# A change to a kernel

A Trainium2 kernel in raw Bass. Each change is traced through the code before it is run; then its result is given, and at the end why.

## The inputs

From the reference program:

~~~python
kernel_name = 'mk_gps_d1_gnn_r8_2e20fa'
~~~

The reference program's inputs, by name, type and shape:

~~~text
x: float32 [12500, 256]
src: int32 [212500]
dst: int32 [212500]
edge_weight: float32 [212500]
L0_gnn_W1: float32 [256, 256]
L0_gnn_b1: float32 [256]
L0_gnn_W2: float32 [256, 256]
L0_gnn_b2: float32 [256]
L0_gnn_eps: float32 [1]
L0_mix_w_qkv: float32 [768, 256, 5]
L0_mix_bn_gamma: float32 [768]
L0_mix_bn_beta: float32 [768]
L0_mix_w_dw: float32 [768, 1, 5]
L0_mix_w_pw: float32 [768, 32, 1]
L0_mix_w_res: float32 [256, 512, 1]
L0_mix_b_res: float32 [256]
L0_ffn_attention_mask: float32 [8, 1, 1, 512]
L0_ffn_wr: float32 [256, 1]
L0_ffn_br: float32 [1]
L0_ffn_w1: float32 [256, 1024]
L0_ffn_b1: float32 [1024]
L0_ffn_w2: float32 [1024, 256]
L0_ffn_b2: float32 [256]
~~~

## The kernel

This version passes the check below. Parts that the changes do not touch are left out, as marked.

~~~python
from contextlib import ExitStack
import numpy as np
import concourse.bass as bass
from concourse import mybir
ALU = mybir.AluOpType
ACT = mybir.ActivationFunctionType
F32 = mybir.dt.float32
I32 = mybir.dt.int32
BF16 = mybir.dt.bfloat16
AX_X = mybir.AxisListType.X
P = 128
D = 256
C = 2
# ... lines 14 to 18 left out
WINDOWS = 4
G = 7
LN_EPS = 1e-5
# ... lines 22 to 27 left out
class Link:
    def __init__(self, eng, sem, per, i):
        self.eng, self.sem, self.per, self.n, self.i = eng, sem, per, 0, i
    def __call__(self, ins):
        self.n += 1
        ins.then_inc(self.sem, 1)
        self.eng.wait_ge(self.sem, self.i * self.per + self.n)
    def close(self):
        assert self.n == self.per, (self.n, self.per)
def build(nc, a, out):
    x, dst, edges = a["x"], a["dst"], a["edges"]
    N, E = x.shape[0], a["n_edges"]
    NT = -(-N // P)
    NS = NT // 2
    LAST = N - (NT - 1) * P
# ... lines 43 to 48 left out
    TOP = N // 2 - 1
# ... lines 50 to 52 left out
    with ExitStack() as ctx:
        def sb(name, shape, dt=F32):
            return ctx.enter_context(nc.sbuf_tensor(name, shape, dt))
        def psum(name, shape, dt=F32):
            return ctx.enter_context(nc.psum_tensor(name, shape, dt))
        def sem(name):
            return ctx.enter_context(nc.semaphore(name))
# ... lines 60 to 66 stand in the diff
        h0T = resident[:, :].rearrange("p (c n) -> p c n", c=C)
        window = [sb(f"window{b}", [P, SLOTS, 3], I32) for b in range(WINDOWS)]
        window_dst = [sb(f"window_dst{b}", [P, SLOTS]) for b in range(WINDOWS)]
        msg = [sb(f"msg{s}", [P, D]) for s in range(RING)]
        sel = [sb(f"sel{s}", [P, P]) for s in range(RING)]
        rem_msg = sb("rem_msg", [P, D])
        rem_sel = sb("rem_sel", [P, P])
        rem_edges = sb("rem_edges", [P, 3], I32)
        rem_dst = sb("rem_dst", [P, 1])
        bounds = sb("bounds", [1, 2 * NT], I32)
        ident = sb("ident", [P, P])
        zeros = sb("zeros", [P, P])
        ones = sb("ones", [P, P])
        below = sb("below", [P, P])
        iota = sb("iota", [P, P])
        tile_col = sb("tile_col", [P, NT])
        wqkvT = sb("wqkvT", [P, C, QC * P])
        mixW = sb("mixW", [P, QC, P])
        wresT = sb("wresT", [P, 4, D])
        w1T = sb("w1T", [P, C, D])
        w2T = sb("w2T", [P, C, D])
        b2_row = sb("b2_row", [P, D])
        bres_row = sb("bres_row", [P, D])
        wr_row = sb("wr_row", [P, D])
        cols = sb("cols", [P, 64])
        b1_col, br_col, eps_col, eps1_col = cols[:, 0:2], cols[:, 2:3], cols[:, 3:4], cols[:, 4:5]
        gam, bet, wdw = cols[:, 8:14], cols[:, 14:20], cols[:, 20:26]
# ... lines 94 to 99 stand in the diff
            n = 1
            for s in shape:
                n *= s
            v = base[:, at:at + n]
            if len(shape) == 2:
                v = v.rearrange("p (a b) -> p a b", b=shape[1])
            if len(shape) == 3:
                v = v.rearrange("p (a b c) -> p a b c", b=shape[1], c=shape[2])
            return v
        banks = [psum(f"bank{b}", [P, 512]) for b in range(5)]
        qkv = psum("qkv", [P, 3, 2, 2, P])
        agg = banks[3:5]
# ... lines 112 to 133 left out
        def tables_load(pool):
# ... lines 135 to 143 left out
            for k in range(2):
                nc.gpsimd.indirect_dma_start(
                    out=border[k][:NT].bitcast(I32), out_offset=None, in_=dst.rearrange("(r j) -> r j", j=P),
                    in_offset=bass.IndirectOffsetOnAxis(ap=lohi_i[:NT, k:k + 1], axis=0)
# ... lines 148 to 248 left out
        def tables_tensor(pe):
            pe.wait_ge(h0T_ready, 4 * G)
            pe.wait_ge(ends_ready, 1)
            for k in range(2):
                nc.tensor.transpose(banks[k][0:EC, 0:P], ends[:, k, :], ident[:, :]).then_inc(ends_turned, 1)
# ... lines 254 to 261 left out
        xlast_clear, s0_ready = sem("xlast_clear"), sem("s0_ready")
        xn_ready, xn_stored = sem("xn_ready"), [sem(f"xn_stored{h}") for h in range(2)]
        ln_in, ln_out, h0_ready = sem("ln_in"), sem("ln_out"), sem("h0_ready")
        h0_turned, h0T_ready, gram_used = sem("h0_turned"), sem("h0T_ready"), sem("gram_used")
# ... lines 266 to 275 left out
        def norm_cols(h):
            pair = [view(st[h], 56 + 16 * q, 2, 8)[:, :, 0:G] for q in range(3)]
            return pair + [st[h][:, 104 + 8 * q:104 + 8 * q + G] for q in range(4)]
        def newton(v, link, y, x_, t):
            link(v.tensor_tensor(t, y, y, ALU.mult))
            link(v.scalar_tensor_tensor(t, t, -0.5, x_, ALU.mult, ALU.mult))
            link(v.scalar_tensor_tensor(y, t, 1.5, y, ALU.add, ALU.mult))
# ... lines 283 to 288 left out
        def norm_sync(sp):
            def load(g, h):
                sp.dma_start(xb[h], node_rows(x, g * G, G)).then_inc(x_landed[h], 16)
            def store(g, h):
                sp.dma_start(node_rows(xn_dram, g * G, G), xnb[h]).then_inc(xn_stored[h], 16)
            load(0, 0)
            load(1, 1)
            with sp.Fori(0, NG // 2 - 2) as u:
                for h in range(2):
                    sp.wait_ge(xn_ready, u * 2 + (h + 1))
                    load(u * 2 + (h + 2), h)
                    store(u * 2 + h, h)
            sp.wait_ge(xn_ready, NG - 3)
            load(NG - 2, 0)
            store(NG - 4, 0)
            sp.wait_ge(xn_ready, NG - 2)
            sp.dma_start(xb[1][:, 0:G - 1], node_rows(x, (NG - 1) * G, G - 1)).then_inc(x_landed[1], 16)
            sp.wait_ge(xlast_clear, 1)
            sp.dma_start(xb[1][0:LAST, G - 1], x[(NT - 1) * P:N, :]).then_inc(x_landed[1], 16)
            store(NG - 3, 1)
            for h in range(2):
                sp.wait_ge(xn_ready, NG - 1 + h)
                store(NG - 2 + h, h)
        stats_ready = sem("stats_ready")
        def norm_vector(dve, stats_turn):
            v = nc.vector
            def step(g, h, landed, before):
                link = Link(dve, norm_link, NORM_LINKS, g)
                stats = view(st[h], 0, G, 6)
                mv = view(st[h], 42, G, 2)
                var, y, t, num, den, ln, s0 = norm_cols(h)
                dve.wait_ge(x_landed[h], landed)
                for k in range(G - 1):
                    v.bn_stats(stats[:, k], xb[h][:, k])
                v.bn_stats(stats[:, G - 1], xb[h][:, G - 1]).then_inc(stats_ready, 1)
                if isinstance(g, int):
                    dve.wait_ge(stats_ready, g + 1)
                else:
                    counted(dve, stats_ready, stats_turn)
# ... lines 328 to 333 stand in the diff
                newton(v, link, y, var, t)
                if before is not None:
                    dve.wait_ge(xn_stored[h], before * 16)
                    dve.wait_ge(h0_ready, before * (2 * G) + (h - 1) * G)
                for k in range(G):
                    ins = v.tensor_scalar(xnb[h][:, k], xb[h][:, k], mv[:, k, 0:1], y[:, 0, k:k + 1],
                                          ALU.subtract, ALU.mult)
# ... lines 341 to 346 stand in the diff
                link(v.tensor_scalar(den, num, -1.0, 1.0, ALU.mult, ALU.add))
                link(v.reciprocal(den, den))
# ... lines 349 to 354 stand in the diff
            step(2, 0, 32, 1)
# ... lines 356 to 368 left out
        def norm_scalar(act):
            turned = act.alloc_register("turned")
            act.reg_mov(turned, 1)
            load_ln_exp(act)
            def rsqrt_table(g, h):
# ... lines 374 to 377 left out
                nc.scalar.activation(y, t, ACT.Exp, scale=-0.5).then_inc(rsqrt_seed, 1)
                link.close()
            def log(g, h):
                num, den, ln, s0 = norm_cols(h)[3:]
                act.wait_ge(ln_in, g + 1)
                nc.scalar.activation(ln, num, ACT.Ln).then_inc(ln_out, 1)
            def scale(g, h, k):
                s0 = norm_cols(h)[6]
                if k == 0:
                    act.wait_ge(s0_ready, g + 1)
                    if not (isinstance(g, int) and g < 2):
                        act.wait_ge(gram_used, g * G - G)
                nc.scalar.activation(hb[h][:, k], xnb[h][:, k], ACT.Copy, scale=s0[:, k:k + 1]).then_inc(h0_ready, 1)
# ... lines 391 to 397 left out
            def step(g, h):
                rsqrt_table(g + 1, 1 - h)
                for k in range(G):
                    copy(g, k)
                    if k == 2:
                        log(g + 1, 1 - h)
                    if k >= G - 3:
                        for m in range(2 * (k - (G - 3)), 2 * (k - (G - 3)) + 2):
                            scale(g + 1, 1 - h, m)
                scale(g + 1, 1 - h, G - 1)
# ... lines 408 to 422 left out
            def step(g, h, first):
                for k in range(G):
                    pe.wait_ge(h0_ready, g * G + (k + 1))
                    if not first:
                        pe.wait_ge(h0T_ready, g * G + (k + 1 - G))
                    for c in range(C):
                        ins = nc.tensor.transpose(turn_bank[k][:, c * P:(c + 1) * P], hb[h][:, k, c * P:(c + 1) * P],
                                                  ident[:, :])
                    ins.then_inc(h0_turned, 1)
                    for c in range(C):
                        ins = nc.tensor.matmul(gram[:, c * D:(c + 1) * D], hb[h][:, k, c * P:(c + 1) * P], hb[h][:, k],
                                               start=False, stop=False, skip_group_check=True)
                    ins.then_inc(gram_used, 1)
# ... lines 436 to 445 left out
        gsb = view(work, 0, C, D)
        gw = view(work, 512, C, QC * P)
        bn_t = view(work, 2048 + 64, 64)
        gram_read, gw_done, gw_read, stat_done, bn_ready = (
            sem("gram_read"), sem("gw_done"), sem("gw_read"), sem("stat_done"), sem("bn_ready"))
        bn_link, bn_var_ready, bn_seed = sem("bn_link"), sem("bn_var_ready"), sem("bn_seed")
        bn_y = bn_t[:, 32:38]
        def bn_scalar(act):
            link = Link(act, act_bn_link, 1, 0)
            act.wait_ge(bn_var_ready, 1)
            link(nc.scalar.activation(bn_t[:, 40:46], bn_t[:, 16:22], ACT.Ln))
            nc.scalar.activation(bn_y, bn_t[:, 40:46], ACT.Exp, scale=-0.5).then_inc(bn_seed, 1)
        act_bn_link = sem("act_bn_link")
        gw_banks = [[banks[0][:, :], banks[1][:, 0:D]], [banks[2][:, :], banks[3][:, 0:D]]]
        def bn_vector(dve):
            v = nc.vector
            link = Link(dve, bn_link, 10, 0)
            mean, hm, t1, t2 = bn_t[:, 0:2], bn_t[:, 8:14], bn_t[:, 16:22], bn_t[:, 24:30]
            for h in range(2):
                dve.wait_ge(xn_stored[h], 16 * (NG // 2))
# ... lines 466 to 471 stand in the diff
                            ).then_inc(gram_read, 1)
# ... lines 473 to 475 left out
            v.tensor_scalar(eps1_col, eps_col, 1.0, None, ALU.add)
            dve.wait_ge(gw_done, 1)
            for c in range(C):
                v.tensor_tensor(gw[:, c, 0:512], gw_banks[c][0], wqkvT[:, c, 0:512], ALU.mult)
                ins = v.tensor_tensor(gw[:, c, 512:768], gw_banks[c][1], wqkvT[:, c, 512:768], ALU.mult)
# ... lines 481 to 486 stand in the diff
            v.tensor_copy(t1, t1).then_inc(bn_var_ready, 1)
            dve.wait_ge(bn_seed, 1)
            newton(v, link, bn_y, t1, t2)
            link(v.tensor_tensor(bn_a, bn_y, gam, ALU.mult))
            link(v.tensor_tensor(t2, hm, bn_a, ALU.mult))
            v.tensor_tensor(bn_b, bet, t2, ALU.subtract).then_inc(bn_ready, 1)
            link.close()
        def bn_tensor(pe):
# ... lines 495 to 497 left out
            for c in range(C):
                for part, (o, n) in enumerate(((0, 512), (512, 256))):
                    for b in range(C):
                        ins = nc.tensor.matmul(gw_banks[c][part], gsb[:, b, c * P:(c + 1) * P], wqkvT[:, b, o:o + n],
                                               start=(b == 0), stop=(b == C - 1))
            ins.then_inc(gw_done, 1)
            pe.wait_ge(gw_read, 1)
            for q in range(QC):
                for c in range(C):
                    nc.tensor.matmul(banks[4][:, q:q + 1], gw[:, c, q * P:(q + 1) * P], ones[:, 0:1],
                                     start=(c == 0), stop=(c == C - 1))
                for c in range(C):
# ... lines 510 to 517 stand in the diff
        v_raw = view(work, 3584, 512)
        rq = view(work, 9408, 512)
        om = view(work, 4096, 512)
        outT = view(work, 4608, 4, P)
        ft = [view(work, 5120 + D * h, D) for h in range(2)]
        sup = [view(work, 5632 + D * h, D) for h in range(2)]
        supT = view(work, 6144, C, 2 * P)
# ... lines 525 to 531 stand in the diff
        sq_ft = [view(work, 8832 + P * h, P).bitcast(BF16) for h in range(2)]
        mix_s = [view(work, 9216 + 64 * h, 64) for h in range(2)]
# ... lines 534 to 538 left out
        s_t = [m[:, 8:10] for m in mix_s]
        n3_y = [m[:, 10:11] for m in mix_s]
# ... lines 541 to 548 stand in the diff
        slot_used = sem("slot_used")
        msg_landed = [sem(f"msg_landed{q}") for q in range(RING)]
# ... lines 551 to 561 left out
        s_seed, var2_ready, var2_seed = sem("s_seed"), sem("var2_ready"), sem("var2_seed")
        act_mix_link, act_tail_link = sem("act_mix_link"), sem("act_tail_link")
# ... lines 564 to 573 stand in the diff
        DVE_AT = dict(scale=(4, 9), out=(7, 12), c=(10, 20), ft=(17, 31), sup=(20, 0), n4=0,
                      f=2, combine=(9, 10), rstd=20, tail_out=(20, 27), stage=(2, 20))
        def after(eng, s, v):
            if not (isinstance(v, int) and v <= 0):
                eng.wait_ge(s, v)
# ... lines 579 to 595 stand in the diff
                sp.dma_start(window[t % WINDOWS][:, :, :].rearrange("p k c -> p (k c)"),
                             edges[bass.ds(first * 3, 3 * WIN)].rearrange("(p n) -> p n", p=P)
                             ).then_inc(window_landed[t % WINDOWS], 16)
# ... lines 599 to 623 stand in the diff
                pool.wait_ge(xn_stored[h], 16 * (NG // 2))
# ... lines 625 to 628 left out
            def rem_chunk(t):
                counted(pool, rem_used, rem)
                at_ = pool.snap(rem_at, min_val=0, max_val=3 * E)
                pool.dma_start(rem_edges[:, :], edges[bass.ds(at_, 3 * P)].rearrange("(p n) -> p n", p=P)
# ... lines 633 to 636 left out
                nc.gpsimd.indirect_dma_start(out=rem_msg[:, :], out_offset=None, in_=xn_dram[:, :],
                                             in_offset=bass.IndirectOffsetOnAxis(ap=rem_edges[:, 0:1], axis=0)
# ... lines 639 to 646 left out
            for t in range(NT):
                pool.wait_ge(window_landed[t % WINDOWS], 16 * (t // WINDOWS + 1))
                for k in range(SLOTS):
                    q = (t * SLOTS + k) % RING
                    pool.wait_ge(slot_used, t * SLOTS + k + 1)
                    nc.gpsimd.indirect_dma_start(
                        out=msg[q][:, :], out_offset=None, in_=xn_dram[:, :],
                        in_offset=bass.IndirectOffsetOnAxis(ap=window[t % WINDOWS][:, k, 0:1], axis=0)
# ... lines 655 to 662 left out
        def main_scalar(act):
# ... lines 664 to 670 left out
            def mix_s_seed(i, h, link):
                act.wait_ge(nsq_ready, i * 2 + (h + 1))
                link(s.activation(s_t[h], nsq[h], ACT.Ln, bias=tiny_col))
                s.activation(s_y[h], s_t[h], ACT.Exp, scale=-0.5).then_inc(s_seed, 1)
            def mix_v(i, h, link):
# ... lines 676 to 681 left out
                s.activation(vs, v_in, ACT.Identity, scale=s_col[h], bias=att_eps_col).then_inc(vs_ready, 1)
# ... lines 683 to 685 left out
            def mix_n3(i, h, link):
# ... lines 687 to 689 left out
                s.activation(n3_y[h], n3_t[h], ACT.Exp, scale=-0.5).then_inc(n3_ready, 1)
            def mix_outT(i, h):
                act.wait_ge(om_turned, i * 2 + (h + 1))
                after(act, ft_done, i * 2 + h)
                s.activation(outT.rearrange("p c n -> p (c n)"), banks[OUT_BANK[h]][:, :], ACT.Copy
# ... lines 695 to 698 left out
            def mix_n4_seed(i, link):
                link(mix_n4(i, 1))
                link(s.activation(n4_t, n4sq, ACT.Ln, bias=tiny_col))
                s.activation(n4_y, n4_t, ACT.Exp, scale=-0.5).then_inc(n4_ready, 1)
            def mix_exp(i):
                act.wait_ge(n4c_ready, i + 1)
                s.activation(e4, n4, ACT.Exp, scale=-2.0).then_inc(th_ready, 1)
# ... lines 706 to 717 stand in the diff
                for c in range(C):
                    ins = s.activation(gT[:, c], banks[W1_BANK][:, c * D:(c + 1) * D], ACT.Relu, bias=b1_col[:, c:c + 1])
                ins.then_inc(g1_ready, 1)
            def mix_h2(i, q):
                after(act, s2_done, i * 2)
                act.wait_ge(h1_done, i * 3 + (q + 1))
                for e in range(2):
                    k = 2 * q + e
                    ins = s.activation(h2T[:, k], banks[H1_BANK[q]][:, e * D:(e + 1) * D], ACT.Relu,
                                       scale=bn_a[:, k:k + 1], bias=bn_b[:, k:k + 1])
                ins.then_inc(h2_ready, 1)
            def step(i, j):
                mix = Link(act, act_mix_link, 10, i)
                tail = Link(act, act_tail_link, 3, j)
                if j is not None:
                    mix_n4_seed(j, tail)
                    tail_supT(j, 0)
                    tail_supT(j, 1)
                    mix_exp(j)
                mix_norms(i, 0)
                mix_s_seed(i, 0, mix)
                if j is not None:
                    tail_g1(j)
                mix_v(i, 0, mix)
                mix_norms(i, 1)
                mix_s_seed(i, 1, mix)
                mix_n3(i, 0, mix)
                mix_outT(i, 0)
                mix_v(i, 1, mix)
                if j is not None:
                    tail_var_seed(j, tail)
                    tail.close()
                mix_n4(i, 0)
                last = isinstance(i, int) and i == NS - 1
                if not last:
                    mix_h2(i + 1, 0)
                    mix_h2(i + 1, 1)
                mix_n3(i, 1, mix)
                mix_outT(i, 1)
                mix.close()
# ... lines 758 to 763 stand in the diff
            step(1, 0)
# ... lines 765 to 767 left out
            tail = Link(act, act_tail_link, 3, NS - 1)
# ... lines 769 to 776 left out
        def main_vector(dve, stats_turn):
# ... lines 778 to 820 left out
            def mix_n4(i, link):
                dve.wait_ge(n4_ready, i + 1)
                newton(v, link, n4_y, n4sq, n4_t)
                v.tensor_tensor(n4, n4sq, n4_y, ALU.mult).then_inc(n4c_ready, 1)
            def mix_f(i, link):
# ... lines 826 to 828 left out
                link(v.reciprocal(n4_t, n4_t))
                link(v.tensor_tensor(e4, e4, n4_t, ALU.mult))
# ... lines 831 to 844 stand in the diff
                if isinstance(j, int):
# ... lines 846 to 863 stand in the diff
                mix = Link(dve, mix_link, MIX_LINKS, i)
                tail = Link(dve, tail_link, TAIL_LINKS, j)
                last = isinstance(i, int) and i == NS - 1
                for k in range(STEP_SLOTS):
# ... lines 868 to 875 left out
                    if j is not None:
                        if k == DVE_AT["sup"][1]:
# ... lines 878 to 931 left out
        def main_tensor(pe):
            te = nc.tensor
# ... lines 934 to 979 left out
            def mix_outT(i, j, h):
# ... lines 981 to 985 left out
                for c in range(4):
                    ins = te.transpose(banks[OUT_BANK[h]][:, c * P:(c + 1) * P], om[:, c * P:(c + 1) * P],
                                       ident[:, :])
                ins.then_inc(om_turned, 1)
            def mix_ft(i, j, h):
                pe.wait_ge(outT_ready, i * 2 + (h + 1))
                if h == 0 and j is not None:
                    pe.wait_ge(w2_read, j * 2 + 1)
                if h == 1:
                    if isinstance(i, int) and i == NS - 1:
                        pe.wait_ge(w2_read, j * 2 + 2)
                    else:
                        pe.wait_ge(h2_ready, i * 3 + 4)
                for c in range(4):
# ... lines 1000 to 1008 stand in the diff
            def tail_w1(j):
# ... lines 1010 to 1014 left out
                for m in range(C):
                    for c in range(C):
                        ins = te.matmul(banks[W1_BANK][:, m * D:(m + 1) * D], w1T[:, c, m * P:(m + 1) * P], supT[:, c],
                                        start=(c == 0), stop=(c == C - 1))
                ins.then_inc(w1_done, 1)
            def tail_w2(j, h):
                pe.wait_ge(g1_ready, j + 1)
                for c in range(C):
# ... lines 1023 to 1026 left out
            def step(i, j):
                for k in range(STEP_SLOTS):
                    edge(i, k)
                    if k % SLOTS == SLOTS - 1:
                        end_tile(i, k // SLOTS)
                    if j is not None:
                        for h in range(2):
                            if k == PE_AT["supT"][h]:
                                tail_supT(j, h)
                        if k == PE_AT["w1"]:
                            tail_w1(j)
                        for h in range(2):
                            if k == PE_AT["w2"][h]:
                                tail_w2(j, h)
                    for h in range(2):
                        if k == PE_AT["qkv"][h]:
                            mix_qkv(i, h)
                        if k == PE_AT["outT"][h]:
                            mix_outT(i, j, h)
                        if k == PE_AT["ft"][h]:
                            mix_ft(i, j, h)
                    for q in range(3):
                        if k == PE_AT["h1"][q] and not (isinstance(i, int) and i == NS - 1):
                            mix_h1(i + 1, q)
            pe.wait_ge(bounds_landed, 16)
# ... lines 1052 to 1057 stand in the diff
            step(1, 0)
            for i in range(2, NS - 1):
# ... lines 1060 to 1077 left out
        reach = view(resident, 17200, TRIES, NT)
# ... lines 1079 to 1083 left out
        hot_r = [view(resident, 14400 + G * P * q, G, P) for q in range(2)]
        hot_q = [view(resident, 14400 + 2 * G * P + G * QW * q, G, QW) for q in range(2)]
# ... lines 1086 to 1088 left out
        cnt_ready, tot_done, bit_link, route_link = sem("cnt_ready"), sem("tot_done"), sem("bit_link"), sem("route_link")
# ... lines 1090 to 1095 stand in the diff
            return nc.gpsimd.affine_select(out=dst_ap, in_=src_ap, compare_op=ALU.is_ge, fill=LOWEST, base=N - 1,
                                           pattern=[[-P, NT]], channel_multiplier=-1)
        def route_pool(pool):
# ... lines 1099 to 1101 left out
            nc.gpsimd.iota(p_col, [[0, 1]], base=0, channel_multiplier=1, allow_small_or_imprecise_dtypes=True
                           ).then_inc(route_consts, 1)
            pool.wait_ge(out_ready, 2 * NS)
# ... lines 1105 to 1107 left out
        def ranks(v, link, counts):
            link(v.tensor_copy(pre, counts[:, 0:NT]))
            link(v.tensor_tensor_scan(incl, ones[:, 0:NT], counts[:, P:P + NT], 0.0, ALU.mult, ALU.add))
            link(v.tensor_tensor(pre, pre, incl, ALU.add))
# ... lines 1112 to 1118 stand in the diff
            v.tensor_reduce(cnt, flag, AX_X, ALU.add).then_inc(cnt_ready, 1)
# ... lines 1120 to 1124 left out
            v.tensor_scalar(kcol, cge, float(2 * TOP - N - 1), float(N - TOP + 1), ALU.mult, ALU.add)
# ... lines 1126 to 1128 left out
            def search(turn, first, n):
                step = Link(dve, bit_link, 5, turn)
                values, low = bits[:, bass.ds(first, n)], bits_f[:, bass.ds(first, 1)]
# ... lines 1132 to 1135 left out
                dve.wait_ge(tot_done, turn + 2)
# ... lines 1137 to 1139 left out
                dve.wait_ge(inc_ready, turn + 1)
# ... lines 1141 to 1177 left out
        def route_tensor(pe):
            te = nc.tensor
            pe.wait_ge(cnt_ready, 1)
            pe.wait_ge(w2_read, 2 * NS)
            te.matmul(banks[0][:, 0:1], ones[:, :], cnt, start=True, stop=True).then_inc(tot_done, 1)
            pe.wait_ge(cnt_ready, 2)
            te.matmul(banks[0][:, 0:1], ones[:, :], cnts[:, 0:1], start=True, stop=True).then_inc(tot_done, 1)
            with pe.Fori(0, ROUNDS) as b:
                pe.wait_ge(cnt_ready, b + 3)
                te.matmul(banks[0][:, 0:TRIES], ones[:, :], cnts, start=True, stop=True).then_inc(tot_done, 1)
# ... lines 1188 to 1190 left out
            te.matmul(banks[1][:, P:P + NT], ones[:, :], eq, start=True, stop=True).then_inc(prefix_done, 1)
            pe.wait_ge(sel_set, 1)
            te.matmul(banks[2][:, 0:NT], below[:, :], selm, start=True, stop=True)
            te.matmul(banks[2][:, P:P + NT], ones[:, :], selm, start=True, stop=True).then_inc(prefix2_done, 1)
# ... lines 1195 to 1208 left out
        fw1 = view(resident, 2048, C, HID)
        fw2 = view(resident, 4096, HC, D)
        fb2_row = at(6144, D)
        fb1 = at(6400, HC)
        pairs = [[view(resident, 6912 + 1024 * f + 512 * j, 2, D) for j in range(2)] for f in range(2)]
        xT = [view(resident, 8960 + 512 * f, C, 2 * P) for f in range(2)]
        hT = view(resident, 9984, HC, 2 * P)
        y_row = [[at(at_ + D * j, D) for j in range(2)] for at_ in (12032, 13856)]
        o_row = [[at(12544 + 512 * f + D * j, D) for j in range(2)] for f in range(2)]
        gather_id = [at(13568 + 2 * f, 2).bitcast(I32) for f in range(2)]
# ... lines 1219 to 1224 stand in the diff
            sem("x_turned"), sem("xT_ready"), sem("hid_done"), sem("hid_read"), sem("y_done"), sem("y_read"),
# ... lines 1226 to 1237 left out
        def ffn_pool(pool):
# ... lines 1239 to 1241 left out
            def gather(g, f):
                if isinstance(g, int):
                    pool.wait_ge(ids_staged, g + 1)
                else:
# ... lines 1246 to 1252 stand in the diff
                if isinstance(g, int):
# ... lines 1254 to 1256 left out
            def scatter(f, tiles=2, n=P):
                for j in range(tiles):
# ... lines 1259 to 1267 stand in the diff
            with pool.Fori(0, (GN - 3) // 2) as u:
# ... lines 1269 to 1281 left out
        def ffn_scalar(act):
            s = nc.scalar
            def turned(g, f):
                act.wait_ge(x_turned, g + 1)
                after(act, hid_done, g * 4 - 4)
                s.activation(xT[f].rearrange("p c n -> p (c n)"), banks[0][:, :], ACT.Copy).then_inc(xT_ready, 1)
# ... lines 1288 to 1297 left out
            turned(0, 0)
            for g in range(2):
                hidden(g)
                turned(g + 1, 1 - g)
            with act.Fori(1, GN // 2) as u:
                for f in range(2):
                    hidden(u * 2 + f)
                    turned(u * 2 + (f + 1), 1 - f)
            hidden(GN - 1)
        def ffn_vector(dve):
            v = nc.vector
# ... lines 1309 to 1316 stand in the diff
                v.tensor_scalar(w_sel[f], w_sel[f], br_col, None, ALU.add).then_inc(w_ready, 1)
            def result(g, f):
                dve.wait_ge(y_done, g + 1)
                dve.wait_ge(w_ready, g + 1)
# ... lines 1321 to 1326 left out
                v.tensor_copy(scatter_id[f], ids[:, bass.ds(g * 2, 2)])
                for j in range(2):
                    ins = v.scalar_tensor_tensor(o_row[f][j], y_row[f][j], w_sel[f][:, j:j + 1], pairs[f][j][:, 0],
# ... lines 1330 to 1344 left out
            group(GN - 3, 0)
# ... lines 1346 to 1356 stand in the diff
                        ins = te.transpose(banks[0][:, (c * 2 + j) * P:(c * 2 + j + 1) * P],
                                           pairs[f][j][:, 1, c * P:(c + 1) * P], ident[:, :])
                ins.then_inc(x_turned, 1)
            def hidden(g, f):
                pe.wait_ge(xT_ready, g + 1)
                for q in range(4):
                    after(pe, hid_read, g * 4 + (q - 3))
                    for e in range(2):
                        k = 2 * q + e
                        for c in range(C):
                            ins = te.matmul(hid_banks[q][:, e * D:(e + 1) * D], fw1[:, c, k * P:(k + 1) * P], xT[f][:, c],
                                            start=(c == 0), stop=(c == C - 1))
# ... lines 1369 to 1474 left out
~~~

## The check

Each version is built for the chip and then run in the instruction-level simulator with its race detector on. The run must end, and the outputs must be finite and agree with the reference within bounds. A version can fail by a data race, a semaphore race, a deadlock, NaN or inf, wrong values, a read of memory that it has not written, or a refusal by the build. The simulator fills memory that was never written with NaN and refuses most reads of bytes that still belong to an earlier tile.

## Change 1, to the kernel above

~~~diff
--- before.py
+++ after.py
@@ -60,7 +60,7 @@
         def dram(name, shape, dt=F32):
             return nc.dram_tensor(name, shape, dt, kind="Internal").ap()
         xn_dram = dram("xn_dram", (NT * P, D))
-        pair_dram = dram("pair_dram", (NT * P, 2 * D))
+        token_dram = dram("token_dram", (NT * P, 2))
         tile_ends_dram = dram("tile_ends_dram", (2, EC, P))
         bounds_dram = dram("bounds_dram", (NT, 2), I32)
         resident = sb("resident", [P, C * NT * P])
@@ -94,6 +94,12 @@
         bn_a, bn_b = cols[:, 26:32], cols[:, 32:38]
         att_eps_col, tiny_col = cols[:, 38:39], cols[:, 39:40]
         h0_sums = sb("h0_sums", [P, C, NT])
+        node_mean = sb("node_mean", [P, NT])
+        node_std = sb("node_std", [P, NT])
+        node_inv = sb("node_inv", [P, NT])
+        out_mv = sb("out_mv", [P, NT, 2])
+        out_y = sb("out_y", [P, NT])
+        token = sb("token", [P, NT, 2])
         route_w = sb("route_w", [P, NT])
         work = sb("work", [P, 11072])
         def view(base, at, *shape):
@@ -328,6 +334,7 @@
                 for k in range(G - 1):
                     v.bn_aggr(mv[:, k], stats[:, k])
                 link(v.bn_aggr(mv[:, G - 1], stats[:, G - 1]))
+                v.tensor_copy(node_mean[:, bass.ds(g * G, G)], mv[:, :, 0])
                 v.tensor_scalar(var[:, 0], mv[:, :, 1], LN_EPS, None, ALU.add)
                 v.tensor_scalar(var[:, 1], mv[:, :, 1], TINY, None, ALU.add).then_inc(var_ready, 1)
                 dve.wait_ge(rsqrt_seed, g + 1)
@@ -341,6 +348,7 @@
                 ins.then_inc(xn_ready, 1)
                 v.tensor_tensor(t[:, 0], var[:, 1], y[:, 1], ALU.mult)
                 link(v.tensor_tensor(t[:, 1], var[:, 0], y[:, 0], ALU.mult))
+                v.tensor_copy(node_std[:, bass.ds(g * G, G)], t[:, 1])
                 v.scalar_tensor_tensor(num, t[:, 0], float(D) ** 0.5, y[:, 0], ALU.mult, ALU.mult)
                 link(v.scalar_tensor_tensor(s0, t[:, 1], float(D) ** -0.5, y[:, 1], ALU.mult, ALU.mult))
                 link(v.tensor_scalar(num, num, 1e-15, BALL, ALU.max, ALU.min))
@@ -349,6 +357,8 @@
                 v.scalar_tensor_tensor(num, num, 1.0, den, ALU.add, ALU.mult).then_inc(ln_in, 1)
                 dve.wait_ge(ln_out, g + 1)
                 v.scalar_tensor_tensor(s0, ln, 0.5, s0, ALU.mult, ALU.mult).then_inc(s0_ready, 1)
+                dve.wait_ge(s0_ready, g + 1)
+                v.tensor_copy(node_inv[:, bass.ds(g * G, G)], s0)
                 link.close()
             step(0, 0, 16, None)
             step(1, 1, 16, None)
@@ -466,6 +476,7 @@
             dve.wait_ge(h0T_ready, NT)
             dve.wait_ge(gram_used, NT)
             link(v.tensor_reduce(mean, h0_sums[:, :, :], AX_X, ALU.add))
+            v.tensor_scalar(node_inv[:, :], node_inv[:, :], 1e-30, None, ALU.max)
             v.tensor_scalar(mean, mean, 1.0 / N, None, ALU.mult)
             dve.wait_ge(gram_done, 1)
             v.tensor_scalar(gsb[:, :, :], gram.rearrange("p (c d) -> p c d", c=C), 1.0 / N, None, ALU.mult
@@ -481,6 +492,7 @@
             ins.then_inc(gw_read, 1)
             dve.wait_ge(stat_done, 1)
             link(v.tensor_copy(hm, banks[4][:, 8:8 + QC]))
+            v.reciprocal(node_inv[:, :], node_inv[:, :])
             link(v.tensor_tensor(t1, hm, hm, ALU.mult))
             link(v.tensor_tensor(t1, banks[4][:, 0:QC], t1, ALU.subtract))
             link(v.tensor_scalar(t1, t1, 0.0, LN_EPS, ALU.max, ALU.add))
@@ -510,8 +522,7 @@
                     ins = nc.tensor.matmul(banks[4][:, 8 + q:9 + q], wqkvT[:, c, q * P:(q + 1) * P],
                                            bn_t[:, c:c + 1], start=(c == 0), stop=(c == C - 1))
             ins.then_inc(stat_done, 1)
-        xin = [view(work, D * h, D) for h in range(2)]
-        xnin = [view(work, 512 + D * h, D) for h in range(2)]
+        xn_row = [[view(work, 512 * turn + D * h, D) for h in range(2)] for turn in range(2)]
         h2T = view(work, 1024, QC, 2 * P)
         rk = view(work, 2560, 512)
         vs = view(work, 3072, 512)
@@ -525,7 +536,8 @@
         gT = view(work, 6656, C, 2 * P)
         u_row = view(work, 7168, D)
         x2b = [view(work, 7424 + D * h, D) for h in range(2)]
-        pair = [view(work, 7936, 2, D), view(work, 10176, 2, D)]
+        base = view(work, 7936, 2, D)
+        x3 = view(work, 10176, 2, D)
         sq_ts = view(work, 8448, QC * P).bitcast(BF16)
         sq_t = view(work, 10688, QC * P // 2).bitcast(BF16).rearrange("p (k c) -> p k c", c=P)
         sq_om = view(work, 8448, D).bitcast(BF16)
@@ -541,8 +553,11 @@
         n3_t = [m[:, 11:12] for m in mix_s]
         pair_s = view(work, 9344, 64)
         n4sq, n4_y, n4_t, n4, e4, f4 = (pair_s[:, 2 * q:2 * q + 2] for q in range(6))
-        tail_mv = view(pair_s, 16, 2, 2)
-        tail_var, tail_y, tail_t, tail_acc = (pair_s[:, 20 + 2 * q:22 + 2 * q] for q in range(4))
+        tail_var, tail_t, tail_acc = (pair_s[:, 20 + 2 * q:22 + 2 * q] for q in range(3))
+        def tail_mv(j):
+            return out_mv[:, 2 * j:2 * j + 2]
+        def tail_y(j):
+            return out_y[:, 2 * j:2 * j + 2]
         f_col = [f4[:, h:h + 1] for h in range(2)]
         tail_stats = [pair_s[:, 32 + 6 * h:38 + 6 * h] for h in range(2)]
         sumk = [m[:, 16:32] for m in mix_s]
@@ -564,10 +579,8 @@
         sup_ready, sup_turned, supT_ready = sem("sup_ready"), sem("sup_turned"), sem("supT_ready")
         w1_done, g1_ready, w2_done, w2_read = sem("w1_done"), sem("g1_ready"), sem("w2_done"), sem("w2_read")
         out_ready = sem("out_ready")
-        xin_landed = [sem(f"xin_landed{h}") for h in range(2)]
-        xnin_landed = [sem(f"xnin_landed{h}") for h in range(2)]
-        pair_stored = [sem(f"pair_stored{h}") for h in range(2)]
-        base_stored = [sem(f"base_stored{h}") for h in range(2)]
+        first_turned, row_ready = sem("first_turned"), sem("row_ready")
+        base_stored = sem("base_stored")
         mix_link, tail_link = sem("mix_link"), sem("tail_link")
         H1_BANK, OUT_BANK, FT_BANK, SUP_BANK, W1_BANK, W2_BANK = (1, 0, 0), (0, 2), (2, 1), (2, 1), 0, (2, 1)
         PE_AT = dict(supT=(0, 1), qkv=(1, 8), w1=4, w2=(7, 7), outT=(9, 26), ft=(15, 28), h1=(15, 21, 34))
@@ -579,17 +592,14 @@
         def row_range(t, first, n):
             return t[bass.ds(first, n), :] if not isinstance(first, int) else t[first:first + n, :]
         def main_sync(sp):
-            def load_xn(i, h):
-                after(sp, sup_ready, i * 2 + (h - 1))
-                sp.dma_start(xnin[h], row_range(xn_dram, i * (2 * P) + h * P, P)).then_inc(xnin_landed[h], 16)
-            def load_x(j, h, n=P):
-                after(sp, out_ready, j * 2)
-                sp.dma_start(xin[h][:n], row_range(x, j * (2 * P) + h * P, n)).then_inc(xin_landed[h], 16)
-            def store(j, h, n=P):
-                sp.wait_ge(out_ready, j * 2 + (h + 1))
-                sp.dma_start(row_range(pair_dram, j * (2 * P) + h * P, P), pair[h].rearrange("p a d -> p (a d)")
-                             ).then_inc(pair_stored[h], 16)
-                sp.dma_start(row_range(out, j * (2 * P) + h * P, n), pair[h][:n, 0]).then_inc(base_stored[h], 16)
+            def store(j):
+                sp.wait_ge(out_ready, 2 * j + 2)
+                if j < NS - 1:
+                    sp.dma_start(out[2 * j * P:2 * (j + 1) * P].rearrange("(t p) d -> p t d", p=P), base
+                                 ).then_inc(base_stored, 16)
+                else:
+                    sp.dma_start(out[(NT - 2) * P:(NT - 1) * P], base[:, 0]).then_inc(base_stored, 16)
+                    sp.dma_start(out[(NT - 1) * P:N], base[:LAST, 1]).then_inc(base_stored, 16)
             def load_window(t):
                 first = sp.value_load(bounds[0:1, 2 * t:2 * t + 1], min_val=0, max_val=ET * P)
                 after(sp, slot_used, RING + (t - WINDOWS + 1) * SLOTS)
@@ -599,25 +609,14 @@
             sp.wait_ge(bounds_landed, 16)
             for t in range(4):
                 load_window(t)
-            sp.wait_ge(bn_ready, 1)
-            load_xn(0, 0)
-            load_xn(0, 1)
-            def step(i):
-                load_xn(i, 0)
-                load_x(i - 1, 0)
-                load_xn(i, 1)
-                load_x(i - 1, 1)
+            for i in range(1, NS):
                 if i + 1 < NS:
                     load_window(2 * i + 2)
                     load_window(2 * i + 3)
-                store(i - 1, 0)
-                store(i - 1, 1)
-            for i in range(1, NS):
-                step(i)
-            load_x(NS - 1, 0)
-            load_x(NS - 1, 1, LAST)
-            store(NS - 1, 0)
-            store(NS - 1, 1, LAST)
+                store(i - 1)
+            store(NS - 1)
+            sp.wait_ge(token_ready, 1)
+            sp.dma_start(token_dram.rearrange("(t p) k -> p t k", p=P), token[:, :, :]).then_inc(token_stored, 16)
         def main_pool(pool):
             pool.wait_ge(bounds_landed, 16)
             for h in range(2):
@@ -706,12 +705,17 @@
             def tail_var_seed(j, link):
                 act.wait_ge(var2_ready, j + 1)
                 link(s.activation(tail_t, tail_var, ACT.Ln))
-                s.activation(tail_y, tail_t, ACT.Exp, scale=-0.5).then_inc(var2_seed, 1)
+                s.activation(tail_y(j), tail_t, ACT.Exp, scale=-0.5).then_inc(var2_seed, 1)
+            def take_row(i, h, turned):
+                s.activation(xn_row[i % 2][h], turned, ACT.Copy, scale=node_inv[:, 2 * i + h:2 * i + h + 1]
+                             ).then_inc(row_ready, 1)
             def tail_supT(j, h):
                 act.wait_ge(sup_turned, j * 2 + (h + 1))
                 after(act, w1_done, j)
                 s.activation(supT[:, :, h * P:(h + 1) * P], banks[SUP_BANK[h]][:, 0:D].rearrange("p (c n) -> p c n", c=C),
                              ACT.Copy).then_inc(supT_ready, 1)
+                if j + 1 < NS:
+                    take_row(j + 1, h, banks[SUP_BANK[h]][:, D:2 * D])
             def tail_g1(j):
                 act.wait_ge(w1_done, j + 1)
                 after(act, w2_done, j * 2)
@@ -758,6 +762,9 @@
                 if not last:
                     mix_h2(i + 1, 2)
             act.wait_ge(bn_ready, 1)
+            act.wait_ge(first_turned, 1)
+            for h in range(2):
+                take_row(0, h, banks[2][:, h * D:(h + 1) * D])
             for q in range(3):
                 mix_h2(0, q)
             step(0, None)
@@ -831,14 +838,15 @@
                 link(v.scalar_tensor_tensor(f4, e4, BALL, n4_y, ALU.min, ALU.mult))
             def take_sup(i, h):
                 dve.wait_ge(agg_done, i * 2 + (h + 1))
-                dve.wait_ge(xnin_landed[h], i * 16 + 16)
+                dve.wait_ge(row_ready, i * 2 + (h + 1))
                 after(dve, sup_turned, i * 2 + (h - 1))
-                v.scalar_tensor_tensor(sup[h], xnin[h], eps1_col, agg[h][:, 0:D], ALU.mult, ALU.add
+                v.scalar_tensor_tensor(sup[h], xn_row[i % 2][h], eps1_col, agg[h][:, 0:D], ALU.mult, ALU.add
                                        ).then_inc(sup_ready, 1)
             def combine(j, h, link):
                 dve.wait_ge(w2_done, j * 2 + (h + 1))
-                dve.wait_ge(xin_landed[h], j * 16 + 16)
-                v.tensor_tensor(u_row, xin[h], banks[W2_BANK[h]][:, 0:D], ALU.add).then_inc(w2_read, 1)
+                t = 2 * j + h
+                v.scalar_tensor_tensor(u_row, xn_row[j % 2][h], node_std[:, t:t + 1], banks[W2_BANK[h]][:, 0:D],
+                                       ALU.mult, ALU.add).then_inc(w2_read, 1)
                 dve.wait_ge(w2_read, j * 2 + (h + 1))
                 link(v.scalar_tensor_tensor(x2b[h], ft[h], f_col[h], u_row, ALU.mult, ALU.add))
                 v.bn_stats(tail_stats[h], x2b[h]).then_inc(stats_ready, 1)
@@ -846,18 +854,18 @@
                     dve.wait_ge(stats_ready, NG + 2 * j + h + 1)
                 else:
                     counted(dve, stats_ready, stats_turn)
-                link(v.bn_aggr(tail_mv[:, h], tail_stats[h]))
+                link(v.bn_aggr(tail_mv(j)[:, h], tail_stats[h]))
             def tail_variance(j):
-                v.tensor_scalar(tail_var, tail_mv[:, :, 1], LN_EPS, None, ALU.add).then_inc(var2_ready, 1)
+                v.tensor_scalar(tail_var, tail_mv(j)[:, :, 1], LN_EPS, None, ALU.add).then_inc(var2_ready, 1)
             def tail_rstd(j, link):
                 dve.wait_ge(var2_seed, j + 1)
-                newton(v, link, tail_y, tail_var, tail_t)
+                newton(v, link, tail_y(j), tail_var, tail_t)
             def tail_out(j, h, link):
-                after(dve, pair_stored[h], j * 16)
-                after(dve, base_stored[h], j * 16)
-                link(v.tensor_scalar(pair[h][:, 1], x2b[h], tail_mv[:, h, 0:1], tail_y[:, h:h + 1], ALU.subtract, ALU.mult))
-                v.tensor_tensor_reduce(u_row, pair[h][:, 1], wr_row[:, :], 1.0, 0.0, ALU.mult, ALU.add, tail_acc[:, h:h + 1])
-                link(v.tensor_tensor(pair[h][:, 0], x2b[h], pair[h][:, 1], ALU.add))
+                after(dve, base_stored, j * 16)
+                t = 2 * j + h
+                link(v.tensor_scalar(x3[:, h], x2b[h], out_mv[:, t, 0:1], out_y[:, t:t + 1], ALU.subtract, ALU.mult))
+                v.tensor_tensor_reduce(u_row, x3[:, h], wr_row[:, :], 1.0, 0.0, ALU.mult, ALU.add, tail_acc[:, h:h + 1])
+                link(v.scalar_tensor_tensor(base[:, h], x2b[h], node_mean[:, t:t + 1], x3[:, h], ALU.add, ALU.add))
                 v.tensor_scalar(route_w[:, bass.ds(j * 2 + h, 1)], tail_acc[:, h:h + 1], br_col, None, ALU.add
                                 ).then_inc(out_ready, 1)
             def step(i, j):
@@ -1000,9 +1008,16 @@
                     ins = te.matmul(banks[FT_BANK[h]][:, 0:D], outT[:, c], wresT[:, c],
                                     start=(c == 0), stop=(c == 3))
                 ins.then_inc(ft_done, 1)
+            def turn_row(i, h, to):
+                t = 2 * i + h
+                for c in range(C):
+                    ins = te.transpose(to[:, c * P:(c + 1) * P], h0T[:, c, t * P:(t + 1) * P], ident[:, :])
+                return ins
             def tail_supT(j, h):
                 pe.wait_ge(sup_ready, j * 2 + (h + 1))
                 pe.wait_ge(ft_read if h else outT_ready, j * 2 + 2)
+                if j + 1 < NS:
+                    turn_row(j + 1, h, banks[SUP_BANK[h]][:, D:2 * D])
                 for c in range(C):
                     ins = te.transpose(banks[SUP_BANK[h]][:, c * P:(c + 1) * P], sup[h][:, c * P:(c + 1) * P], ident[:, :])
                 ins.then_inc(sup_turned, 1)
@@ -1052,6 +1067,8 @@
             pe.wait_ge(bn_ready, 1)
             te.matmul(agg[0][:, 0:1], zeros[:, :], zeros[:, 0:1], start=True, stop=True).then_inc(slot_used, RING)
             te.matmul(agg[0][:, 0:1], zeros[:, :], zeros[:, 0:1], start=True, stop=True).then_inc(rem_used, 1)
+            turn_row(0, 0, banks[2][:, 0:D])
+            turn_row(0, 1, banks[2][:, D:2 * D]).then_inc(first_turned, 1)
             for q in range(3):
                 mix_h1(0, q)
             step(0, None)
@@ -1090,6 +1107,7 @@
         mask_ready, prefix_done, sel_set, prefix2_done = (
             sem("mask_ready"), sem("prefix_done"), sem("sel_set"), sem("prefix2_done"))
         inc_ready = sem("inc_ready")
+        token_ready, token_stored = sem("token_ready"), sem("token_stored")
         hot_link = sem("hot_link")
         hot_ready, hot_used, ids_done, ids_ready = sem("hot_ready"), sem("hot_used"), sem("ids_done"), sem("ids_ready")
         def only_nodes(pool, dst_ap, src_ap):
@@ -1112,7 +1130,11 @@
             link(v.tensor_tensor(pre, pre, counts[:, P:P + NT], ALU.subtract))
         def route_vector(dve):
             v = nc.vector
-            link = Link(dve, route_link, 20, 0)
+            link = Link(dve, route_link, 22, 0)
+            link(v.tensor_scalar(token[:, :, 1], out_y[:, :], 1.0, None, ALU.add))
+            link(v.reciprocal(token[:, :, 1], token[:, :, 1]))
+            v.tensor_tensor(token[:, :, 0], out_mv[:, :, 0], node_mean[:, :], ALU.add)
+            v.tensor_tensor(token[:, :, 1], token[:, :, 1], out_y[:, :], ALU.mult).then_inc(token_ready, 1)
             dve.wait_ge(wm_ready, 1)
             dve.wait_ge(route_consts, 1)
             link(v.tensor_scalar(flag, wm, 0.0, None, ALU.is_ge))
@@ -1219,6 +1241,7 @@
         scatter_id = [at(13572 + 2 * f, 2).bitcast(I32) for f in range(2)]
         w_sel = [at(13576 + 2 * f, 2) for f in range(2)]
         w_dump = at(13600, D)
+        sel_mk = [view(resident, 13856 + 512 + 4 * f, 2, 2) for f in range(2)]
         ffn_params = sem("ffn_params")
         ids_staged, pair_landed = sem("ids_staged"), [sem(f"pair_landed{f}") for f in range(2)]
         x_turned, xT_ready, hid_done, hid_read, y_done, y_read, y_ready = (
@@ -1246,7 +1269,11 @@
                     counted(pool, ids_staged, stage)
                 for j in range(2):
                     nc.gpsimd.indirect_dma_start(
-                        out=pairs[f][j].rearrange("p a d -> p (a d)"), out_offset=None, in_=pair_dram[:, :],
+                        out=pairs[f][j][:, 0], out_offset=None, in_=out[:, :],
+                        in_offset=bass.IndirectOffsetOnAxis(ap=gather_id[f][:, j:j + 1], axis=0)
+                    ).then_inc(pair_landed[f], 16)
+                    nc.gpsimd.indirect_dma_start(
+                        out=sel_mk[f][:, j], out_offset=None, in_=token_dram[:, :],
                         in_offset=bass.IndirectOffsetOnAxis(ap=gather_id[f][:, j:j + 1], axis=0)
                     ).then_inc(pair_landed[f], 16)
             def finished(g):
@@ -1259,9 +1286,8 @@
                     nc.gpsimd.indirect_dma_start(
                         out=out[:, :], out_offset=bass.IndirectOffsetOnAxis(ap=scatter_id[f][:n, j:j + 1], axis=0),
                         in_=o_row[f][j][:n], in_offset=None).then_inc(scattered[f], 16)
-            for h in range(2):
-                pool.wait_ge(pair_stored[h], 16 * NS)
-                pool.wait_ge(base_stored[h], 16 * NS)
+            pool.wait_ge(base_stored, 16 * NS + 16)
+            pool.wait_ge(token_stored, 16)
             gather(0, 0)
             gather(1, 1)
             pool.reg_mov(stage, 3)
@@ -1309,8 +1335,13 @@
             def stage(g, f):
                 v.tensor_copy(gather_id[f], ids[:, bass.ds(g * 2, 2)]).then_inc(ids_staged, 1)
             def weigh(g, f):
-                dve.wait_ge(pair_landed[f], g * 16 + (32 - 16 * f))
+                dve.wait_ge(pair_landed[f], g * 32 + (64 - 32 * f))
                 link = Link(dve, w_link, 2, g)
+                for j in range(2):
+                    ins = v.tensor_scalar(pairs[f][j][:, 1], pairs[f][j][:, 0], sel_mk[f][:, j, 0:1], sel_mk[f][:, j, 1:2],
+                                          ALU.subtract, ALU.mult)
+                ins.then_inc(normed, 1)
+                dve.wait_ge(normed, g + 1)
                 for j in range(2):
                     link(v.tensor_tensor_reduce(w_dump, pairs[f][j][:, 1], wr_row[:, :], 1.0, 0.0, ALU.mult, ALU.add,
                                                 w_sel[f][:, j:j + 1]))
@@ -1346,11 +1377,11 @@
             weigh(GN - 1, 0)
             result(GN - 2, 1)
             result(GN - 1, 0)
-        w_ready = sem("w_ready")
+        w_ready, normed = sem("w_ready"), sem("normed")
         def ffn_tensor(pe):
             te = nc.tensor
             def turn(g, f):
-                pe.wait_ge(pair_landed[f], g * 16 + (32 - 16 * f))
+                pe.wait_ge(normed, g + 1)
                 after(pe, xT_ready, g)
                 for c in range(C):
                     for j in range(2):
~~~

### Trace

**Step 1, the hunks.**
- `pair_dram` becomes `token_dram` (NT*P, 2).
- New SBUF: `node_mean`, `node_std`, `node_inv`, `out_y` [P, NT]; `out_mv`, `token` [P, NT, 2].
- Norm step: three `tensor_copy` into columns g*G..g*G+6.
- bn: max, then reciprocal, in place on `node_inv`.
- `xin`/`xnin` become `xn_row[2][2]` over work 0..1024; `pair` becomes `base` (7936) and `x3` (10176).
- `tail_mv`, `tail_y` move to per-node columns.
- Semaphores: `first_turned`, `row_ready`, one `base_stored`; the load semaphores go.
- Sync: no row loads, one store per pair, a token store.
- Scalar: `take_row`. Vector: `take_sup`, `combine`, `tail_out`.
- Tensor: `turn_row` into columns 256..511 of banks 2 and 1; the first pair fills bank 2.
- Route: `token`, Link of 22. FFN: `sel_mk`, two gathers per j, `normed`.

**Step 2, norm copies.** `node_mean` reads `mv` after `link(v.bn_aggr(mv[:, G - 1], ...))`, so `mv` is complete. `node_std` reads `t[:, 1]` after its link; `t[:, 1]` = var[:,0]*y[:,0] = sqrt(var+eps), matching `xnb`, which used `y[:, 0]`. `node_inv` reads `s0` after `dve.wait_ge(s0_ready, g + 1)`. None uses `link`, so NORM_LINKS still agrees. For g=0 the columns are 0..6, for g=1 7..13, and for NG-1 the last seven. The next writer of these temporaries is step g+2: the scalar engine's write of `t` waits on a var_ready that follows the copies on the Vector queue.

**Step 3, is `node_inv` read before its last copy lands?** In bn, `link(v.tensor_reduce(mean, ...))` is issued after that copy and its completion is awaited before the max. The reciprocal follows `link(v.tensor_copy(hm, ...))`, issued after the max. Scalar reads only after `act.wait_ge(bn_ready, 1)`, raised by a later Vector instruction. The Trainium skill's VectorE page warns that the drain does not make a same-engine read safe; here a semaphore stands between each pair.

**Step 4, padding rows.** Could 0 times infinity arise? `ALU.max` with 1e-30 makes the reciprocal at most 1e30. A cleared padding row has mean 0, so xn = 0, h0 = 0 and the row is 0 times at most 1e30 = 0. Finite.

**Step 5, the first rows.** `turn_row(0, 0..1)` fills bank 2 after bn_ready. Bank 2 was `gw_banks[1][0]`, read by Vector before `gw_read`, hence before bn_ready. Scalar waits `first_turned`, copies to `xn_row[0]` (work 0..511, formerly `gsb`, whose matmuls ended before `stat_done`). The next writer of bank 2 is `mix_ft(0, None, 0)` at k=15, which waits `outT_ready` 1, raised by Scalar after both `take_row(0, ...)`. The bank is quiet.

**Step 6, later rows in PSUM.** `tail_supT(j, 0)` at k=0 of step j+1 writes bank 2, upper half. Its former tenant is `mix_outT(j, ., 1)`, read out by `outT_ready` 2j+2, which is awaited. `tail_supT(j, 1)` writes bank 1 upper; its tenant is `h1` q=0 of pair j+1. `mix_ft(j, ., 1)` at k=28 already waited `h2_ready` j*3+4, which is mix_h2(j+1, 0). `turn_row` runs only if j+1 < NS, so i=j is not the last and that branch holds. `sup_turned` rises on the last sup transpose; the TensorE page says matmuls complete in program order, so the row is complete too. Bits cleared by these transposes matter only in banks 1 and 2, where no accumulation is open.

Does `take_row` collide with `tail_w2` at k=7 in the same banks? `pe.wait_ge(g1_ready, j + 1)` follows both take_rows in Scalar's strict FIFO: `tail_supT(j,0)`, `tail_supT(j,1)`, ..., `tail_g1(j)`. No overlap. `tail_w1` uses bank 0.

**Step 7, `xn_row` reuse and counts.** row_ready is 2i+h+1 after `take_row(i, h)`: 1, 2, then 3, 4, ... up to 2NS. `take_sup(i, h)` asks exactly that. At i=1, k=20, Vector needs 3; Scalar supplies it after `sup_turned` 1, which needs `take_sup(0, 0)` from step 0 only. No cycle.

Overwrite: `take_row(j+1, h)` fills slot (j+1)%2, last read by `combine(j-1, h)` at k=9/10 of step j. It waits on sup_turned, fed by `take_sup(j, 0)` at k=20 of step j, later on Vector. Ordered. Middle trip j=5: slot 0, last reader combine(4) in step 5, before take_sup(5, 0).

**Step 8, arithmetic.** `combine` forms xn*std + W2, lacking the mean; normalisation is unaffected by a row shift, and `base` adds `node_mean`. Then base - m = (x2 - m)(1 + y) with m = out mean + node mean, so x3 = (base - m)*y/(1 + y), as `token` holds. The recomputation in FFN is exact up to rounding. `combine` has one PSUM tensor input, which is legal.

**Step 9, stores.** `store(j)` waits out_ready 2j+2; `tail_out(j, h)` waits base_stored 16j before writing `base`. Only DMA j-1 can be outstanding there. Total is 16(NS-1)+32 = 16NS+16, equal to Pool's wait, so no partial count meets it. Removed `sp.wait_ge(bn_ready, 1)` guarded only the removed loads. The token store waits `token_ready`, raised by the last of the four writes on Vector; Pool waits `token_stored` before any gather. The second tile of the last pair stores LAST rows, so `out` stays within N.

**Step 10, route.** Two extra links, 20 to 22. `out_y` and `out_mv` were finished under links. The tokens do not wait on Sync, so the Sync wait closes no circle.

**Step 11, FFN gathers.** Four DMAs per group, 64 per gather: g=0 needs 64, g=1 (f=1) 32+32=64, g=2 needs 128, g=3 128. Right. `sel_mk` occupies resident 14368..14375, after `y_row[1]` (13856+512) and before `hot_r` at 14400.

`normed` counts one per group; `weigh(GN-1)` precedes `result(GN-2)`, so the PE's `turn(g+1)` does not depend on a later result. The bodies of `group` and the PE loop are left out.

**Step 12, gathering from `out` while scattering into it.** Could a gather for g+2 read a row group g is writing? Selected ids are distinct, so real rows differ. Padding ids in the last group come from left-out lines; if they name row 0, its scatter would be early, and the waits that order it (`scattered`, `finished`) are mostly left out. Pairs: `weigh` now writes `pairs[f][j][:, 1]`, read by PE transposes of g-2; the gather of g is issued after `finished`, which follows that group's result, so the transposes are past.

**Step 13, space.** Growth is 8*NT floats per partition, around 2 to 3 KiB; RING and SLOTS are left out, so no total can be formed.

**Step 14, weighing.** No printed line yields a fault. The riskiest access is Scalar's read of the upper half of banks 2 and 1, closed by `pe.wait_ge(g1_ready, j + 1)`; the least visible is the gather from `out` beside scatters. The forecast is a pass.

Verdict before the run: it passes the check (chance of passing: 77 in 100).

### Result

The version passed the check. It also gave the right result on a Trainium2 chip.

## Why change 1 passed

A near version failed with a data race:

~~~text
RaceCondition: Single-core race (core 0)
READ(node_inv) without proper synchronization with prior op WRITE(node_inv) which is DVE instruction #565, but this READ is only synchronized with DVE instructions through #564.
Prior Instruction I-19509 : DVE TensorCopy wait:S[s0_ready]>=14 out=[dt.float32@node_inv_set+91:[[98, 128], [1, 7]]] in=[dt.float32@work_set+11030:[[11072, 128], [1, 7]]] 
[cut]
~~~

From that version to this one:

~~~diff
--- before.py
+++ after.py
@@ -470,5 +470,5 @@
         def bn_vector(dve):
             v = nc.vector
-            link = Link(dve, bn_link, 11, 0)
+            link = Link(dve, bn_link, 10, 0)
             mean, hm, t1, t2 = bn_t[:, 0:2], bn_t[:, 8:14], bn_t[:, 16:22], bn_t[:, 24:30]
             for h in range(2):
@@ -476,7 +476,6 @@
             dve.wait_ge(h0T_ready, NT)
             dve.wait_ge(gram_used, NT)
+            link(v.tensor_reduce(mean, h0_sums[:, :, :], AX_X, ALU.add))
             v.tensor_scalar(node_inv[:, :], node_inv[:, :], 1e-30, None, ALU.max)
-            link(v.tensor_reduce(mean, h0_sums[:, :, :], AX_X, ALU.add))
-            link(v.reciprocal(node_inv[:, :], node_inv[:, :]))
             v.tensor_scalar(mean, mean, 1.0 / N, None, ALU.mult)
             dve.wait_ge(gram_done, 1)
@@ -494,4 +493,5 @@
             dve.wait_ge(stat_done, 1)
             link(v.tensor_copy(hm, banks[4][:, 8:8 + QC]))
+            v.reciprocal(node_inv[:, :], node_inv[:, :])
             link(v.tensor_tensor(t1, hm, hm, ALU.mult))
             link(v.tensor_tensor(t1, banks[4][:, 0:QC], t1, ALU.subtract))
~~~

The weakest point is the last `v.tensor_copy(node_inv[:, bass.ds(g * G, G)], s0)`, whose completion increments no semaphore, followed in `bn_vector` by an in-place `ALU.max` over all of `node_inv`.

In this version `link(v.tensor_reduce(mean, h0_sums[:, :, :], AX_X, ALU.add))` stands between them. It is issued after the copy, and its completion is awaited before the max. The reciprocal comes after `link(v.tensor_copy(hm, ...))`, which covers the max in the same way. Scalar reads `node_inv` only after `bn_ready`.

In the near version the max came before that linked reduce. The message names the write as DVE #565, a TensorCopy that waited for `s0_ready` >= 14 and filled columns 91 to 97 of 98: the last norm step. The read is synchronized only through #564. The reader's own line is cut, so that it is the max is likely. The waits in front of it, on `xn_stored`, `h0T_ready` and `gram_used`, do not show #565 complete.

The deciding rule is in the message and on the Trainium skill's VectorE page: queue order and the drain do not make a same-engine read after a write safe, and an awaited semaphore does. This version passed the simulator and was also right on a chip. The near version on a chip: not run.

The trace in hindsight. Step 3 decided it: it names the linked reduce between the last copy and the max, which is the order the near version lacked. Step 14 ranked the PSUM rows as riskiest, while the near run broke on `node_inv`, a point already closed in step 3.

Recounted: 16(NS-1)+32 = 16NS+16, FFN waits of 64, 64, 128, 128, `sel_mk` at 14368 to 14375. With NT = 98 from the message, step 13's 8*NT floats are 3,136 bytes.

Steps 4, 11 and 12 leaned on left-out lines: the clearing of padding rows, the FFN loop bodies, and `finished` with the padding ids. The pass settles those for this input; space is settled by the build.

To carry over. When a Vector instruction is added that reads what an earlier Vector instruction wrote without a semaphore, find an awaited completion issued between the two. Moving a linked instruction from before the read to after it removes that cover.
